# A change to a kernel

A Trainium2 kernel in raw Bass. Each change is traced through the code before it is run; then its result is given, and at the end why.

## The inputs

The reference program's inputs, by name, type and shape:

~~~text
L0_attn_x: float32 [4, 1024, 128]
L0_attn_w_q: float32 [128, 1024]
L0_attn_w_k: float32 [128, 1024]
L0_attn_w_v: float32 [128, 1024]
L0_attn_w_proj: float32 [1024, 128]
L0_attn_b_proj: float32 [128]
L0_attn_ln_gamma: float32 [128]
L0_attn_ln_beta: float32 [128]
L0_ffn_gate_w: float32 [32, 128]
L0_ffn_gate_bias: float32 [32]
L0_ffn_w_gate: float32 [32, 64, 128]
L0_ffn_w_up: float32 [32, 64, 128]
L0_ffn_w_down: float32 [32, 128, 64]
L0_ffn_sh_gate: float32 [128, 128]
L0_ffn_sh_up: float32 [128, 128]
L0_ffn_sh_down: float32 [128, 128]
L1_attn_W_qkv: float32 [128, 384]
L1_attn_b_qkv: float32 [384]
L1_attn_W_out: float32 [128, 128]
L1_attn_b_out: float32 [128]
L1_ffn_Wg: float32 [128, 8]
L1_ffn_bg: float32 [8]
L1_ffn_W1: float32 [8, 128, 512]
L1_ffn_b1: float32 [8, 512]
L1_ffn_W2: float32 [8, 512, 128]
L1_ffn_b2: float32 [8, 128]
L1_ffn_gamma: float32 [128]
L1_ffn_beta: float32 [128]
L2_attn_A_real: float32 [128]
L2_attn_A_imag: float32 [128]
L2_attn_B_real: float32 [128]
L2_attn_B_imag: float32 [128]
L2_attn_C_real: float32 [128]
L2_attn_C_imag: float32 [128]
L2_attn_D: float32 [128]
L2_ffn_w_router: float32 [128, 8]
L2_ffn_b_router: float32 [8]
L2_ffn_w1: float32 [8, 128, 512]
L2_ffn_b1: float32 [8, 512]
L2_ffn_w2: float32 [8, 512, 128]
L2_ffn_b2: float32 [8, 128]
L3_attn_Wq: float32 [128, 256]
L3_attn_bq: float32 [256]
L3_attn_Wk: float32 [128, 256]
L3_attn_bk: float32 [256]
L3_attn_Wv: float32 [128, 256]
L3_attn_bv: float32 [256]
L3_attn_Wg: float32 [128, 256]
L3_attn_bg: float32 [256]
L3_attn_Wo: float32 [256, 128]
L3_attn_bo: float32 [128]
L3_ffn_index_b: int32 [256]
L3_ffn_index_t: int32 [256]
L3_ffn_sw1: float32 [64, 128]
L3_ffn_sb1: float32 [64]
L3_ffn_sw2: float32 [64, 128]
L3_ffn_sb2: float32 [64]
L3_ffn_sw3: float32 [128, 64]
L3_ffn_sb3: float32 [128]
L3_ffn_s_ln_g: float32 [64]
L3_ffn_s_ln_b: float32 [64]
L3_ffn_sg_w: float32 [1, 128]
L3_ffn_sg_b: float32 [1]
L3_ffn_eg_w: float32 [8, 128]
L3_ffn_eg_b: float32 [8]
L3_ffn_exp_bias: float32 [8]
L3_ffn_ew1: float32 [8, 64, 128]
L3_ffn_eb1: float32 [8, 64]
L3_ffn_ew2: float32 [8, 64, 128]
L3_ffn_eb2: float32 [8, 64]
L3_ffn_ew3: float32 [8, 128, 64]
L3_ffn_eb3: float32 [8, 128]
L3_ffn_sel_ln_g: float32 [64]
L3_ffn_sel_ln_b: float32 [64]
~~~

## The kernel

This version passes the check below. Parts that the changes do not touch are left out, as marked.

~~~python
import concourse.bass as bass
from concourse import mybir
from contextlib import ExitStack
F32 = mybir.dt.float32
F16 = mybir.dt.float16
BF16 = mybir.dt.bfloat16
I32 = mybir.dt.int32
U32 = mybir.dt.uint32
ALU = mybir.AluOpType
ACT = mybir.ActivationFunctionType
AX = mybir.AxisListType
P = 128
D = 128
BATCH, SEQ = 4, 1024
TOK = BATCH * SEQ
NT = TOK // P
# ... lines 17 to 19 left out
DMA = 16
BLANK = 8
NOWHERE = 65536
ROW = D + 2
class Stage:
    def __init__(self, nc, name):
        self.nc, self.name, self.stack, self.sems = nc, name, ExitStack(), []
# ... lines 27 to 33 left out
    def sb(self, name, shape, dt=F32):
        return self.stack.enter_context(self.nc.sbuf_tensor(f"{self.name}_{name}", shape, dt))
    def ps(self, name, shape, dt=F32):
        return self.stack.enter_context(self.nc.psum_tensor(f"{self.name}_{name}", shape, dt))
    def sem(self, name):
        self.sems.append(self.nc.alloc_semaphore(f"{self.name}_{name}"))
        return self.sems[-1]
# ... lines 41 to 43 left out
    def __init__(self, eng, sem):
        self.eng, self.sem, self.n = eng, sem, 0
    def __call__(self, ins, base=0):
# ... lines 47 to 56 left out
        block = st.block()
        @block.gpsimd
        def _(pool):
            nc.gpsimd.memset(ident[:], 0.0).then_inc(cleared, 1)
            pool.wait_ge(cleared, 1)
            nc.gpsimd.affine_select(out=ident[:], in_=ident[:], compare_op=ALU.not_equal, fill=1.0, base=0,
                                    pattern=[[-1, P]], channel_multiplier=1).then_inc(made, 1)
            pool.wait_ge(made, 1)
class FirstNorm:
    NG = 4
    GT = NT // NG
    def __init__(self, st, nc, ident, x_d, x, xn, xnT, turns):
        self.nc, self.ident, self.x_d, self.x, self.xn, self.xnT, self.turns = nc, ident, x_d, x, xn, xnT, turns
        self.stats, self.moments = st.sb("stats", [P, NT, 6]), st.sb("moments", [P, NT, 2])
        self.var, self.std, self.rstd, self.shift = (st.sb(n, [P, NT]) for n in ("norm_var", "norm_std", "norm_rstd", "norm_shift"))
        self.loaded = [st.sem(f"x_in{g}") for g in range(self.NG)]
        self.step, self.var_ready, self.std_ready, self.xn_ready, self.scale_ready, self.turned, self.evacuated = (
            st.sem(n) for n in ("norm_step", "var_ready", "std_ready", "xn_ready", "scale_ready", "x_turned", "x_evacuated"))
# ... lines 75 to 78 left out
    def load(self, sp):
        for g in range(self.NG):
            sp.dma_start(self.x[:, self.own(g), :], rows(self.x_d)[:, self.own(g), :]).then_inc(self.loaded[g], DMA)
    def begin(self, dve):
        self.dve, self.link = dve, Chain(dve, self.step)
    def statistics(self, g):
        V, c = self.nc.vector, self.own(g)
# ... lines 86 to 94 left out
        V, c = self.nc.vector, self.own(g)
        self.dve.wait_ge(self.std_ready, g + 1)
        self.link(V.reciprocal(self.rstd[:, c], self.std[:, c]))
        V.scalar_tensor_tensor(out=self.shift[:, c].unsqueeze(2), in0=self.moments[:, c, 0:1], scalar=-1.0, in1=self.rstd[:, c].unsqueeze(2),
                               op0=ALU.mult, op1=ALU.mult).then_inc(self.scale_ready, 1)
    def normalise_first(self):
        V = self.nc.vector
# ... lines 102 to 125 left out
def wide_attention_stage(nc, xnT, normed_by, w_q, w_k, w_v, o_d, sums_d, inv_d, max_d, w_d):
# ... lines 127 to 141 left out
    PARTS = ((0, 0), (0, 1), (1, 0))
# ... lines 143 to 150 left out
    BLK = 32
    BLOCKS = P // BLK
# ... lines 153 to 165 left out
        w_in = prob[:].rearrange("p n h q -> p (n h q)")[:, 0:3 * SEQ].rearrange("p (n e) -> p n e", n=3)
        w_all = [esum[:].rearrange("p s c h q -> p (s c h q)")[:, part * 2 * SEQ:(part + 1) * 2 * SEQ].bitcast(F16)[:, 0:3 * SEQ]
                 .rearrange("p (n e) -> p n e", n=3) for part in range(2)]
        score = st.ps("score", [P, 2, heads, CH])
# ... lines 170 to 182 left out
        block = st.block()
# ... lines 184 to 191 left out
        def inputs():
            tokens = [(xnT[:, b * SEQ:(b + 1) * SEQ], [x[:, b * SEQ:(b + 1) * SEQ] for x in x_all], X_SCALE) for b in range(BATCH)]
            return tokens[:1] + [(w_in[:, n, :], [part[:, n, :] for part in w_all], W_SCALE) for n in range(3)] + tokens[1:]
# ... lines 195 to 592 left out
class NarrowInputs:
    HEADS, R, HG, PAIR = 16, 8, 4, 2
    NP, COL, NG, ROWS = HG // PAIR, P // HG, HEADS // HG, P // PAIR
    Q_PARTS, K_PARTS = (0, 0, 1, 1, 0, 2), (0, 1, 0, 1, 2, 0)
    KT = SEQ // P
    LOADS = 2 * len(Q_PARTS) * PAIR
    FIRST_STORES = 2 * 3 + NG
    STORES = FIRST_STORES
    def __init__(self, ctx, nc, q_d, k_d, v_d):
        self.nc, self.q_d, self.k_d, self.v_d = nc, q_d, k_d, v_d
        sb = lambda name, shape, dt: ctx.enter_context(nc.sbuf_tensor(f"narrow_{name}", shape, dt))
# ... lines 604 to 606 left out
        sem = lambda name: nc.alloc_semaphore(f"narrow_{name}")
        self.loaded, self.v_loaded = ([sem(f"{n}{s}") for s in range(2)] for n in ("loaded", "v_loaded"))
        self.filled, self.first_stored, self.stored = sem("filled"), sem("first_stored"), sem("inputs_stored")
        self.sems = [*self.loaded, *self.v_loaded, self.filled, self.first_stored, self.stored]
    def fill(self, pool):
        for n in range(self.PAIR):
            row = n * self.ROWS + self.ROWS // 2
            self.nc.gpsimd.memset(self.ke[row:row + self.ROWS // 2, :, :, :], 1.0).then_inc(self.filled, 1)
            pool.wait_ge(self.filled, n + 1)
        self.nc.gpsimd.memset(self.v[:], 1.0).then_inc(self.filled, 1)
    def load(self, sp, i, slot):
        b, g, count = i // self.NG, i % self.NG, self.HG * self.R
        for dst, src, order in ((self.qe, self.q_d, self.Q_PARTS), (self.ke, self.k_d, self.K_PARTS)):
            for blk, part in enumerate(order):
                parts = src[part][bass.ds(g * count, count), bass.ds(b * SEQ, SEQ)].rearrange("(m n r) t -> n r m t", n=self.PAIR, r=self.R)
                for n in range(self.PAIR):
                    row = n * self.ROWS + blk * self.R
                    sp.dma_start(dst[row:row + self.R, slot, :, :], parts[n]).then_inc(self.loaded[slot], DMA)
# ... lines 625 to 638 left out
def narrow_attention_stage(nc, inputs, o_d, l_d, max_d, owner_d, attention, beside):
    R, HG, PAIR, NP, COL, NG, KT = (inputs.R, inputs.HG, inputs.PAIR, inputs.NP, inputs.COL, inputs.NG, inputs.KT)
# ... lines 641 to 643 left out
    NQ = SEQ // CH
# ... lines 645 to 648 left out
    RING = 3
# ... lines 650 to 652 left out
    BLK = 32
# ... lines 654 to 659 left out
        qe, ke, v, loaded, v_loaded, LOADS = inputs.qe, inputs.ke, inputs.v, inputs.loaded, inputs.v_loaded, inputs.LOADS
# ... lines 661 to 667 left out
        score = st.ps("score", [P, RING, CH])
# ... lines 669 to 671 left out
        stored = [st.sem(f"stored{half}") for half in range(NQ)]
        peeked, maxed, merged, max_ready, scored, exped, weighed, read_out = (
            st.sem(n) for n in ("peeked", "maxed", "merged", "max_ready", "scored", "exped", "weighed", "read_out"))
        block = st.block()
        SHIFTS = PAIR
        STORES = 2 * HG
        BLOCKS = P // BLK
# ... lines 679 to 739 left out
        def _(pool):
            for c in range(NQ):
                nc.gpsimd.memset(nmax[:, c, :], 0.0).then_inc(cleared, 1)
            for half in range(NQ):
                nc.gpsimd.memset(out[:, half, 0:1], 0.0).then_inc(stored[half], 1)
            def hold(n):
                pool.wait_ge(scored, U * (n // SENDS) + LEAD + n % SENDS * (U - LEAD) // SENDS)
            job.run(pool, nc, hold)
# ... lines 748 to 855 left out
def broadcast_rows(vec, n=P):
    return vec.partition_broadcast(n)
def output_projection(nc, name, o_d, sums_d, scale, w, bias, residual, s, beside=None):
    KH = o_d.shape[0] // P
    with Stage(nc, name) as st:
        o = st.sb("o", [P, 2, KH, CH])
        wt = st.sb("wt", [P, KH, D])
        bias_b = st.sb("bias_b", [P, D])
# ... lines 864 to 867 left out
        consts, inverted, divided = (st.sem(n) for n in ("consts", "inverted", "divided"))
        o_loaded = [st.sem(f"o_loaded{n}") for n in range(2)]
        projected, summed, biased = st.sem("projected"), st.sem("summed"), st.sem("biased")
        block = st.block()
# ... lines 872 to 878 left out
        def _(pool):
            if job:
                job.run(pool, nc)
        @block.sync
        def _(sp):
# ... lines 884 to 887 left out
            def load(i, slot, first):
                if not first:
                    sp.wait_ge(projected, i - 1)
                sp.dma_start(o[:, slot, :, :], o_d.rearrange("(k p) t -> p k t", p=P)[:, :, bass.ds(i * CH, CH)]
                             ).then_inc(o_loaded[slot], DMA)
                if sums_d is not None:
                    sp.dma_start(sums[:, slot, :, :], sums_d.rearrange("(k p) t -> p k t", p=P)[:, :, bass.ds(i * CH, CH)]
                                 ).then_inc(o_loaded[slot], DMA)
# ... lines 896 to 937 left out
def project_and_route_stage(nc, ident, o_d, w, bias, s, xnT, router, router_bias, beside, gated):
    KH = o_d.shape[0] // P
    E = 32
    TURN = 4
    with Stage(nc, "out0") as st:
        o = st.sb("o", [P, 2, KH, CH])
        wt, bias_b = st.sb("wt", [P, KH, D]), st.sb("bias_b", [P, D])
        y = st.sb("y", [P, 2, TPC, D])
        wr, wT = st.sb("wr", [E, D]), st.sb("wT", [P, E])
        router_b = st.sb("router_b", [P, E])
        score, pick, tmp = (st.sb(n, [P, NT, E]) for n in ("score", "pick", "masked"))
# ... lines 949 to 952 left out
        before = st.sb("before", [P, 8, 8])
# ... lines 954 to 956 left out
        lg = st.ps("lg", [P, NT, E])
# ... lines 958 to 960 left out
        consts, projected, biased, summed = (st.sem(n) for n in ("consts", "projected", "biased", "summed"))
        o_loaded = [st.sem(f"o_loaded{n}") for n in range(2)]
        names = ("router_in", "made", "w_turned", "w_ready", "logits", "route_step", "scored", "share_ready", "share_turned", "share_copied", "share_out")
        (router_in, made, w_turned, w_ready, logits, route_step, scored, share_ready, share_turned, share_copied, share_out) = (st.sem(n) for n in names)
        gated_in = st.sem("gated_in")
        block = st.block()
# ... lines 967 to 988 left out
        def _(pool):
            nc.gpsimd.memset(before[:], 1.0).then_inc(made, 1)
            pool.wait_ge(made, 1)
            nc.gpsimd.affine_select(out=before[:], in_=before[:], compare_op=ALU.is_ge, fill=0.0, base=-1,
                                    pattern=[[1, 8], [-1, 8]], channel_multiplier=0).then_inc(made, 1)
            job.square(pool, nc)
# ... lines 995 to 1024 left out
        def _(act):
            job.root(act, nc)
            act.wait_ge(logits, 1)
            nc.scalar.activation(score[:], lg[:], ACT.Sigmoid).then_inc(scored, 1)
            for n in range(NT // TURN):
                act.wait_ge(share_turned, n + 1)
                nc.scalar.activation(share[:, n * TURN * P:(n + 1) * TURN * P], turned[:, n % 2, :], ACT.Copy).then_inc(share_copied, 1)
        @block.vector
        def _(dve):
# ... lines 1034 to 1110 left out
            for k in range(3, 8):
                job.double(dve, k)
            take(6)
            for k in range(8, job.LOG):
# ... lines 1115 to 1121 stand in the diff
    norm = s_norm or f_norm
    picks = not f_turned and f_d.shape[0] == 2 * TOK
    last_stage = x_out is not None
    with Stage(nc, name) as st:
        f = None if f_turned else st.sb("f", [P, NT, D])
# ... lines 1127 to 1131 left out
        ftp = st.ps("ftp", [P, 2, GT, D]) if f_turned else None
        tp = st.ps("tp", [P, 2, GT * P])
        consts, dve_step, f_tp = st.sem("consts"), st.sem("dve_step"), st.sem("f_tp")
        loaded = [st.sem(f"loaded{g}") for g in range(NG)]
        var_in, std_in, factors_in, normed_in, ready_in = (st.sem(f"{n}_in") for n in ("var", "std", "factors", "normed", "ready"))
# ... lines 1137 to 1142 stand in the diff
        @block.sync
        def _(sp):
            for g in range(NG):
                for j, dst in enumerate((f, f2) if picks else () if f_turned else (f,)):
                    sp.dma_start(dst[:, grp(g), :], rows(f_d[j * TOK:(j + 1) * TOK, :])[:, grp(g), :]).then_inc(loaded[g], DMA)
# ... lines 1148 to 1153 stand in the diff
                    sp.dma_start(rows(x_out)[:, grp(g), :], x[:, grp(g), :]).then_inc(stored, DMA)
                elif xn_d is not None:
                    sp.wait_ge(xn_ready, g + 1)
# ... lines 1157 to 1162 stand in the diff
            link = Chain(dve, dve_step)
            def statistics(n, src, eps, ready):
                for t in range(GT):
# ... lines 1166 to 1233 left out
        def _(pe):
            def turn_f(g):
                if g >= 2:
                    pe.wait_ge(gated, g - 1)
# ... lines 1238 to 1247 stand in the diff
                    pe.wait_ge(xn_ready, g + 1)
                    if g >= 2:
                        pe.wait_ge(evacuated, g - 1)
# ... lines 1251 to 1256 stand in the diff
                act.wait_ge(var_in, g + 1)
                nc.scalar.activation(std[:, 0, :], var[:, 0, :], ACT.Sqrt).then_inc(std_in, 1)
                act.wait_ge(factors_in, g + 1)
                for t in range(GT):
                    last = nc.scalar.activation(into(g)[:, t, :], into(g)[:, t, :], ACT.Identity, scale=rstd[:, 0, t:t + 1],
                                                bias=shift[:, 0, t:t + 1])
# ... lines 1263 to 1278 left out
            def norm_x(g):
                act.wait_ge(factors_x, g + 1)
                for t in range(GT):
                    last = nc.scalar.activation(s[:, g * GT + t, :], x[:, g * GT + t, :], ACT.Identity, scale=rstd[:, 1, t:t + 1],
                                                bias=shift[:, 1, t:t + 1])
                last.then_inc(xn_ready, 1)
            def evacuate(g):
                act.wait_ge(turned, g + 1)
                nc.scalar.activation(xnT[:, g * GT * P:(g + 1) * GT * P], tp[:, g % 2, :], ACT.Copy).then_inc(evacuated, 1)
# ... lines 1288 to 1290 left out
            for g in range(NG):
# ... lines 1292 to 1297 left out
                if not last_stage:
                    if g:
                        evacuate(g - 1)
# ... lines 1301 to 1306 stand in the diff
    def __init__(self, ctx, nc, weights, share_d):
        self.HT = 17
        self.nc, self.weights, self.share_d = nc, weights, share_d
        self.raw = ctx.enter_context(nc.sbuf_tensor("gated_raw", [P, 3, self.HT, P], F32))
        self.powers = ctx.enter_context(nc.sbuf_tensor("gated_powers", [P, SsmPowers.KEPT, SEQ], F32))
        self.stored = nc.alloc_semaphore("powers_stored")
    def load(self, sp, loaded):
# ... lines 1314 to 1321 left out
def gated_experts_stage(nc, ident, xnT, gated, fT):
    E = 32
# ... lines 1324 to 1327 left out
    PARTS = ((0, 0), (0, 1), (1, 0))
# ... lines 1329 to 1333 left out
    with Stage(nc, "experts0") as st:
# ... lines 1335 to 1348 left out
        block = st.block()
# ... lines 1350 to 1423 left out
        def _(act):
# ... lines 1425 to 1436 left out
            def high(n):
# ... lines 1438 to 1496 left out
class ExpertWeights:
    LOADS, OTHERS = 1, 2
    UNROLL = 4
    def __init__(self, ctx, nc, name, weights_d, blocks):
        self.weights_d, self.blocks = weights_d, blocks
        E, _, F = weights_d[0].shape
        sb = lambda n, shape, dt=F32: ctx.enter_context(nc.sbuf_tensor(f"{name}_{n}", shape, dt))
        self.w1, self.w2, self.b2 = sb("w1", [P, self.UNROLL, F]), sb("w2", [P, E * F]), sb("b2", [P, E * D])
        self.raw_b1, self.expert = sb("raw_b1", [E * F // P, P]), sb("expert", [1, blocks], I32)
        self.x = sb("x", [P, self.UNROLL, ROW])
    def load(self, sp, loaded):
        w2_d = self.weights_d[2]
        sp.dma_start(self.w2[:].rearrange("p (k d) -> p k d", d=D), w2_d.rearrange("e (k p) d -> p (e k) d", p=P)).then_inc(loaded, DMA)
# ... lines 1510 to 1528 left out
class RowScatter:
    def __init__(self, st, held, send_d, share_d, xs_d, weights, blank_d=None):
        self.held, self.send_d, self.share_d, self.xs_d, self.weights, self.blank_d = held, send_d, share_d, xs_d, weights, blank_d
        self.share = st.sb("share", [P, 2, NT])
        self.send = st.sb("send", [P, 2, NT], I32)
        self.rows = st.sb("sent_rows", [P, NT, ROW])
        self.loaded, self.sent, self.weights_in = st.sem("send_loaded"), st.sem("sent"), st.sem("weights_in")
# ... lines 1536 to 1540 left out
    def load(self, sp):
        sp.dma_start(self.send[:], self.send_d[:]).then_inc(self.loaded, DMA)
        sp.dma_start(self.share[:], self.share_d[:]).then_inc(self.loaded, DMA)
# ... lines 1544 to 1584 left out
class DividedProjection:
    AT = 4
    ROUNDS = NT // AT
    EARLY = 3
    def __init__(self, ctx, nc, o_d, sums_d, inv_d, scale, w, bias, s):
        self.nc, self.o_d, self.sums_d, self.inv_d, self.scale, self.w, self.bias, self.s = nc, o_d, sums_d, inv_d, scale, w, bias, s
        self.heads = sums_d.shape[0]
        assert TOK == P // self.heads * CH
        sb = lambda n, shape: ctx.enter_context(nc.sbuf_tensor(f"project_{n}", shape, F32))
        self.o, self.wt, self.bias_b = sb("o", [P, TOK]), sb("wt", [P, D]), sb("bias", [P, D])
        self.EARLY_STORES = 2 * NarrowInputs.HG * (BATCH - 1) * NarrowInputs.NG
    def within(self, st):
        self.inv, self.sums = st.sb("attn_inv", [P, NCH, CH]), st.sb("attn_sums", [P, CH])
        self.sums_in, self.inv_out, self.o_in, self.inverted, self.scaled, self.divided, self.projected, self.summed = (
            st.sem(n) for n in ("sums_in", "inv_out", "o_in", "inverted", "scaled", "divided", "proj_done", "proj_summed"))
        self.inv_in = [st.sem(f"inv_in{n}") for n in range(NCH)]
        return self
# ... lines 1602 to 1606 left out
        own = slice(0, TOK - SEQ)
# ... lines 1608 to 1610 left out
    def load(self, sp):
        own = slice(TOK - SEQ, TOK)
        sp.dma_start(self.sums[:], self.pieces(self.sums_d)).then_inc(self.sums_in, DMA)
        sp.dma_start(self.o[:, own], self.o_d[:, own]).then_inc(self.o_in, DMA)
# ... lines 1615 to 1623 left out
        V = self.nc.vector
# ... lines 1625 to 1630 left out
        own = slice(i * CH, (i + 1) * CH)
# ... lines 1632 to 1643 left out
        own = self.tiles(r)
        self.nc.vector.tensor_tensor(self.s[:, own[0]:own[-1] + 1, :], bank[:].rearrange("p (t d) -> p t d", d=D),
                                     self.bias_b[:].unsqueeze(1).to_broadcast([P, len(own), D]), ALU.add).then_inc(self.summed, 1)
def sorted_experts_stage(nc, name, ident, xs_d, weights, y_d, job=None):
    E = 8
    F = 4 * D
    FT = F // P
    UNROLL, blocks = weights.UNROLL, weights.blocks
# ... lines 1652 to 1656 left out
    with Stage(nc, name) as st:
# ... lines 1658 to 1669 left out
        stored, kept = st.sem("stored"), st.sem("kept")
        loaded, w1_in = ([st.sem(f"{n}{u}") for u in range(UNROLL)] for n in ("loaded", "w1_in"))
        if job:
            job.within(st)
        block = st.block()
# ... lines 1675 to 1722 left out
        def _(pool):
            def keep(n):
                wait_tile(pool, n, n % UNROLL)
                nc.gpsimd.tensor_copy(result[:, n, :], x[:, n % UNROLL, D:ROW].bitcast(I32)).then_inc(kept, 1)
            def send(n):
# ... lines 1728 to 1806 left out
        def _(dve):
# ... lines 1808 to 1834 left out
                iterations(dve, with_division, attention)
            else:
                iterations(dve, body)
# ... lines 1838 to 1858 stand in the diff
            st.sb(n, full) for n in ("score", "shifted", "mask", "hot", "weight", "rank", "place", "place2"))
        pair, pair2 = st.sb("pair", four), st.sb("pair2", four)
        before = st.sb("before", [P, E, E])
        earlier, ones = st.sb("earlier", [P, P]), st.sb("ones", [P, P])
# ... lines 1863 to 1865 left out
        spread = st.sb("spread", [P, E, E])
        slot, wsel = st.sb("slot", [P, 2, NT]), st.sb("wsel", [P, 2, NT])
        send_i = st.sb("send_i", [P, 2, NT], I32)
# ... lines 1869 to 1881 stand in the diff
            return parts[n][:, j, start:start + width] if start < EARLY else later.late[n][:, j, start - EARLY:start - EARLY + width]
        def values_of(start, width):
            tiles = slice(start % EARLY // P, (start % EARLY + width) // P)
# ... lines 1885 to 1899 stand in the diff
                for j, dst in enumerate((q_d, k_d)):
                    sp.wait_ge(low, 2 * CPB * (b + 1) - 1 + j)
                    for which in range(3):
                        sp.dma_start(dst[which][:, cols], part(which, j, b * SEQ, SEQ)).then_inc(done, DMA)
                sp.wait_ge(v_ready, CPB * (b + 1))
                for g in range(HEADS // GROUP):
                    sp.dma_start(v_d[g, cols, :].rearrange("(t p) e -> p t e", p=P),
                                 values_of(b * SEQ, SEQ)[:, :, g * GROUP * HD:(g + 1) * GROUP * HD]).then_inc(done, DMA)
                if b == 1:
                    sp.wait_ge(later.first_stored, DMA * later.FIRST_STORES)
# ... lines 1910 to 1925 stand in the diff
            nc.gpsimd.iota(first_i[:], [[P, blocks]], base=0, channel_multiplier=0).then_inc(built, 1)
            pool.wait_ge(built, 4)
            nc.gpsimd.affine_select(out=before[:], in_=before[:], compare_op=ALU.is_ge, fill=0.0, base=-1,
                                    pattern=[[1, E], [-1, E]], channel_multiplier=0).then_inc(built, 1)
            nc.gpsimd.affine_select(out=earlier[:], in_=earlier[:], compare_op=ALU.is_ge, fill=0.0, base=-1,
                                    pattern=[[1, P]], channel_multiplier=-1).then_inc(built, 1)
            pool.wait_ge(built, 6)
            later.fill(pool)
            for n, (dst, src) in enumerate(((send_d, send_i), (weight_d, wsel), (expert_d, owner_i))):
                pool.wait_ge(maps_ready, n + 1)
                pool.dma_start(dst[:], src[:]).then_inc(maps_stored, DMA)
            pool.wait_ge(maps_stored, 3 * DMA)
        @block.tensor
        def _(pe):
            mm = nc.tensor.matmul
            def fill(n):
                c, j = divmod(n, 3)
                if n >= SLOTS:
                    c_old, j_old = divmod(n - SLOTS, 3)
                    if j_old < 2:
                        pe.wait_ge(high, 2 * c_old + j_old + 1)
                        pe.wait_ge(rested, 2 * c_old + j_old + 1)
                    else:
                        pe.wait_ge(v_ready, c_old + 1)
                if j < 2:
                    last = mm(ps[:, n % SLOTS, :], wq[:, j * D:(j + 1) * D], xnT[:, c * CH:(c + 1) * CH], start=True, stop=True)
                else:
                    for t in range(TPC):
# ... lines 1954 to 1979 stand in the diff
        def _(act):
            def first_part(m):
                c, j = divmod(m, 2)
                act.wait_ge(filled, 3 * c + j + 1)
                nc.scalar.activation(part(0, j, c * CH, CH), ps[:, (3 * c + j) % SLOTS, :], ACT.Identity, bias=b_col[:, j:j + 1]
                                     ).then_inc(high, 1)
            def second_part(m):
# ... lines 1987 to 1999 stand in the diff
        def _(dve):
            V = nc.vector
            link = Chain(dve, route_step)
            per_tok = lambda t: over(t[:].unsqueeze(2), full)
            per_expert = lambda t: t[:].unsqueeze(1).to_broadcast(full)
            flat = lambda t: t[:].rearrange("p t i j -> p t (i j)")
            si, sj = over(score[:].unsqueeze(3), four), score[:].unsqueeze(2).to_broadcast(four)
            ranked_0, tallied_0 = ranked[:, 0, :, :], tallied[:, 0, :, :]
            def remainder(m):
                c, j = divmod(m, 2)
                dve.wait_ge(high, m + 1)
                if m >= 2:
                    dve.wait_ge(low, m - 1)
                V.scalar_tensor_tensor(out=rest[:, j, :], in0=ps[:, (3 * c + j) % SLOTS, :], scalar=b_col[:, j:j + 1],
                                       in1=part(0, j, c * CH, CH), op0=ALU.add, op1=ALU.subtract).then_inc(rested, 1)
            def third_part(m):
                c, j = divmod(m, 2)
                dve.wait_ge(middle, m + 1)
                V.tensor_tensor(part(2, j, c * CH, CH), rest[:, j, :], part(1, j, c * CH, CH), ALU.subtract).then_inc(low, 1)
            def values(c):
                dve.wait_ge(filled, 3 * c + 3)
# ... lines 2021 to 2029 stand in the diff
                dve.wait_ge(built, 6)
                dve.wait_ge(exped, 1)
                link(V.reduce_sum(red[:], score[:], AX.X))
                link(V.reciprocal(red[:], red[:]))
                link(V.tensor_tensor(score[:], score[:], per_tok(red), ALU.mult))
            def equals():
                link(V.tensor_tensor(pair2[:], sj, si, ALU.is_equal))
                link(V.tensor_tensor(flat(pair2), flat(pair2),
                                     before[:].rearrange("p i j -> p (i j)").unsqueeze(1).to_broadcast([P, NT, E * E]), ALU.mult))
            def larger():
                link(V.tensor_tensor(pair[:], sj, si, ALU.is_gt))
                link(V.tensor_tensor(flat(pair), flat(pair), flat(pair2), ALU.add))
            def ranks():
                link(V.reduce_sum(rank[:], pair[:], AX.X))
                V.tensor_scalar(mask[:], rank[:], 2.0, None, ALU.is_lt).then_inc(mask_ready, 1)
                dve.wait_ge(mask_ready, 1)
# ... lines 2046 to 2055 left out
            def places():
# ... lines 2057 to 2060 left out
                step = 1
# ... lines 2062 to 2078 left out
            def slots(a):
# ... lines 2080 to 2083 left out
                V.tensor_copy(send_i[:], slot[:]).then_inc(maps_ready, 2)
            def owners():
                link(V.tensor_tensor(past[:], over(first[0:1, :].unsqueeze(2), [1, blocks, E]),
                                     end[0:1, :].unsqueeze(1).to_broadcast([1, blocks, E]), ALU.is_ge))
                link(V.reduce_sum(owner[:], past[:], AX.X))
                link(V.tensor_scalar(owner[:], owner[:], E - 1.0, None, ALU.min))
                V.tensor_copy(owner_i[:], owner[:]).then_inc(maps_ready, 1)
            def step(m):
                if m % 2 == 1:
                    values(m // 2)
# ... lines 2094 to 2123 stand in the diff
    KEPT = 5
    STORES = 3
    def __init__(self, st, A_r, A_i, B_r, B_i, C_r, C_i, kept_d, kept, stored):
        self.vecs, self.kept_d, self.kept, self.stored = (A_r, A_i, B_r, B_i, C_r, C_i), kept_d, kept, stored
        self.par, self.cols = st.sb("par", [P, 6]), st.sb("cols", [P, 13])
        self.turns, self.turn_tmp = st.sb("turns", [P, 3, self.LOG]), st.sb("turn_tmp", [P, 3])
        self.tmp, self.tmp2 = st.sb("tmp", [P, SEQ]), st.sb("tmp2", [P, SEQ])
        self.par_in, self.step, self.squared, self.rooted, self.finished = (
            st.sem(n) for n in ("par_in", "step", "squared", "rooted", "finished"))
        self.based, self.turn_step, self.turned, self.doubled = (st.sem(n) for n in ("based", "turn_step", "turned", "doubled"))
    def load(self, sp):
        for n, vec in enumerate(self.vecs):
            sp.dma_start(self.par[:, n:n + 1], column(vec)).then_inc(self.par_in, DMA)
    def store(self, sp):
        sp.wait_ge(self.doubled, 1)
        for own in (slice(0, 2), slice(4, 5)):
# ... lines 2140 to 2146 left out
        self.dve, self.V, self.link = dve, nc.vector, Chain(dve, self.step)
        V, link = self.V, self.link
        self.r2, self.none, self.inv, self.c, self.sn, self.t, self.t2, self.r, self.wr, self.wi, self.nsn, self.nwi, self.t3 = (
            self.cols[:, n:n + 1] for n in range(13))
# ... lines 2151 to 2197 left out
        last = self.V.tensor_tensor(self.sn, self.sn, self.t, ALU.mult)
# ... lines 2199 to 2206 left out
        G, link = nc.gpsimd, Chain(pool, self.turn_step)
# ... lines 2208 to 2227 left out
        V, link, n = self.V, self.link, 1 << k
# ... lines 2229 to 2233 left out
        link(V.scalar_tensor_tensor(out=Er[:, n:2 * n], in0=Ei[:, 0:n], scalar=nsn, in1=tmp[:, 0:n], op0=ALU.mult, op1=ALU.add))
        last = V.scalar_tensor_tensor(out=Ei[:, n:2 * n], in0=Er[:, 0:n], scalar=sn, in1=tmp2[:, 0:n], op0=ALU.mult, op1=ALU.add)
# ... lines 2236 to 2241 left out
        V, link, tmp, tmp2 = self.V, self.link, self.tmp, self.tmp2
        Er, Ei, Wr, Wi = (self.kept[:, n, :] for n in range(4))
        link(V.tensor_scalar(tmp[:], Er, self.wr, None, ALU.mult))
        link(V.scalar_tensor_tensor(out=Wr, in0=Ei, scalar=self.nwi, in1=tmp[:], op0=ALU.mult, op1=ALU.add))
        link(V.tensor_scalar(tmp2[:], Ei, self.wr, None, ALU.mult))
        V.scalar_tensor_tensor(out=Wi, in0=Er, scalar=self.wi, in1=tmp2[:], op0=ALU.mult, op1=ALU.add).then_inc(self.finished, 1)
def combine_and_send_stage(nc, ident, x, s, f_d, f_norm, xnT, w, bias, blocks, xs_d, weights, powers_d, skip):
    NG = 4
    GT = NT // NG
    E = 8
    CAP = int(1.25 * TOK / E)
    FAR = float(NOWHERE)
    NZ = 4
    KEPT = SsmPowers.KEPT
    wide = [P, GT, D]
    with Stage(nc, "mix1") as st:
# ... lines 2258 to 2262 left out
        zero = st.sb("zero", [P, blocks // NZ, ROW])
        wr, bias_b = st.sb("wr", [P, E]), st.sb("bias_b", [P, E])
        each = [P, GT, E]
        score, shifted, mask, weight, keep, rank, place = (
            st.sb(n, each) for n in ("score", "shifted", "mask", "weight", "keep", "rank", "place"))
        pair, pair2 = st.sb("pair", [P, GT, E, E]), st.sb("pair2", [P, GT, E, E])
        before = st.sb("before", [P, E, E])
# ... lines 2270 to 2275 left out
        send = st.sb("send", [P, 2, NT], I32)
        owner = weights.expert[:].rearrange("a (e b) -> a e b", e=E)
        kept, dd = st.sb("kept", [P, KEPT, SEQ]), st.sb("dd", [P, 1])
# ... lines 2279 to 2283 left out
        lg = st.ps("lg", [P, 2, CH])
        tally = st.ps("tally", [P, 2, GT * E])
        loaded = [st.sem(f"loaded{g}") for g in range(NG)]
# ... lines 2287 to 2292 left out
        (made, zero_made, zeroed, owner_made, logits, shifted_ready, exped, mask_ready, counted, maps_ready, sent, weights_in) = (
            st.sem(n) for n in names)
# ... lines 2295 to 2297 left out
        block = st.block()
# ... lines 2299 to 2354 left out
        def _(dve):
# ... lines 2356 to 2358 left out
            per_expert = lambda t: t[:].unsqueeze(1).to_broadcast(each)
# ... lines 2360 to 2591 left out
class RoutedInputs:
    LOADS = 13
    def __init__(self, ctx, nc, index_b, index_t, sg_w, sg_b, eg_w, eg_b, exp_bias, ew1, eb1, ew2, eb2, ew3, eb3, ln_g, ln_b):
        sb = lambda n, shape, dt=F32: ctx.enter_context(nc.sbuf_tensor(f"chosen_{n}", shape, dt))
        self.M, E, H = index_b.shape[0] // P, 8, 64
        M, F, FT = self.M, E * H, E * H // P
# ... lines 2598 to 2613 left out
    def load(self, sp, index_in, inputs_in):
        for m in range(self.M):
            for dst, src in ((self.ib, self.index_b), (self.it, self.index_t)):
                sp.dma_start(dst[:, m:m + 1], column(src[m * P:(m + 1) * P])).then_inc(index_in, DMA)
        for dst, src in self.pairs:
            sp.dma_start(dst, src).then_inc(inputs_in, DMA)
# ... lines 2620 to 2628 left out
def linear_and_shared_stage(nc, ident, xnT, Wq, bq, Wk, bk, Wv, bv, Wg, bg, Wo, bo, s, sw1, sb1, sw2, sb2, sw3, sb3, ln_g, ln_b, f_d, chosen, xn_d):
    DH = 256
    HALF = DH // P
# ... lines 2632 to 2635 left out
    with Stage(nc, "linattn") as st:
# ... lines 2637 to 2680 left out
            def load(ready, *pairs):
                for dst, src in pairs:
                    sp.dma_start(dst, src).then_inc(ready, DMA)
# ... lines 2684 to 2826 left out
        def _(act):
# ... lines 2828 to 2840 left out
            def copy_group(g):
                act.wait_ge(z_turned, g + 1)
                nc.scalar.activation(zT[0:H, :], late[0:H, :, :].rearrange("h t p -> h (t p)"), ACT.Identity, scale=affine[:, 0:1],
                                     bias=affine[:, 1:2]).then_inc(z_copied, 1)
# ... lines 2845 to 2973 left out
def routed_ffn_stage(nc, ident, f_d, chosen):
    M = chosen.M
# ... lines 2976 to 2978 left out
    with Stage(nc, "routed") as st:
# ... lines 2980 to 2996 left out
        score = st.ps("score", [P, M, E + 1])
# ... lines 2998 to 3130 left out
def recurrent_block_kernel(nc, a, out):
    def scratch(name, shape, dt=F32):
        return nc.dram_tensor(name, shape, dt).ap()
    def inputs(prefix, names):
        return [a[prefix + n] for n in names.split()]
    xn = scratch("xn", [TOK, D])
    f = scratch("f", [TOK, D])
    BLOCKS = 2 * TOK // P + 8
    sorted_x, picked = scratch("sorted_x", [BLOCKS * P, ROW]), [scratch(f"picked{n}", [2 * TOK, D]) for n in range(2)]
    send = scratch("send", [P, 2, NT], I32)
    pick_weight, owner = scratch("pick_weight", [P, 2, NT]), scratch("owner", [1, BLOCKS], I32)
    with ExitStack() as ctx:
        ident = ctx.enter_context(nc.sbuf_tensor("identity", [P, P], F32))
        xnT = ctx.enter_context(nc.sbuf_tensor("xnT", [P, TOK], F32))
        x, s = (ctx.enter_context(nc.sbuf_tensor(n, [P, NT, D], F32)) for n in ("x", "s"))
        make_identity(nc, ident)
        def sorted_experts(layer, weights, job=None):
            sorted_experts_stage(nc, f"experts{layer}", ident, sorted_x[0:weights.blocks * P, :], weights, picked[layer - 1], job)
        o0 = scratch("o0", [8, P, TOK])
        wide_attention_stage(nc, xnT, lambda st, turns: FirstNorm(st, nc, ident, a["L0_attn_x"].rearrange("b t d -> (b t) d"), x, s, xnT, turns),
# ... lines 3151 to 3156 stand in the diff
                                    a["L0_ffn_gate_w"], a["L0_ffn_gate_bias"],
# ... lines 3158 to 3170 stand in the diff
            narrow_attention_stage(nc, first, o1, sums1, scratch("max1", [2, 2, 16, P], BF16), owner, attention,
                                   lambda st: RowScatter(st, s, send, pick_weight, sorted_x, weights, picked[1]))
            sorted_experts(1, weights, attention)
        ROOM = 5 * TOK // 4 // P
        with ExitStack() as held:
            weights = ExpertWeights(held, nc, "experts2", inputs("L2_ffn_", "w1 b1 w2 b2"), ROOM)
            combine_and_send_stage(nc, ident, x, s, picked[0], (a["L1_ffn_gamma"], a["L1_ffn_beta"], 1e-5), xnT,
                                   *inputs("L2_ffn_", "w_router b_router"), ROOM, sorted_x[0:ROOM * P, :], weights, powers,
# ... lines 3179 to 3202 left out
~~~

## The check

Each version is built for the chip and then run in the instruction-level simulator with its race detector on. The run must end, and the outputs must be finite and agree with the reference within bounds. A version can fail by a data race, a semaphore race, a deadlock, NaN or inf, wrong values, a read of memory that it has not written, or a refusal by the build. The simulator fills memory that was never written with NaN and refuses most reads of bytes that still belong to an earlier tile.

## Change 1, to the kernel above

~~~diff
--- before.py
+++ after.py
@@ -1115,7 +1115,7 @@
                 job.double(dve, k)
             job.weigh()
             take(7)
-def combine_stage(nc, name, ident, x, s, s_norm, f_d, f_turned, f_norm, x_out, xn_d, xnT):
+def combine_stage(nc, name, ident, x, s, s_norm, f_d, f_turned, f_norm, x_out, xn_d, xnT, ahead=None):
     NG = 4
     GT = NT // NG
     wide = [P, GT, D]
@@ -1137,6 +1137,8 @@
         var_x, std_x, factors_x, xn_ready = (st.sem(n) for n in ("var_x", "std_x", "factors_x", "xn_ready"))
         summed, gated, x_ready = (st.sem(n) for n in ("summed", "gated", "x_ready"))
         turned, evacuated, stored = (st.sem(n) for n in ("turned", "evacuated", "stored"))
+        if ahead:
+            ahead.within(st)
         block = st.block()
         grp = lambda g: slice(g * GT, (g + 1) * GT)
         into = lambda g: (s if s_norm else f)[:, grp(g), :]
@@ -1148,6 +1150,8 @@
                 if g == 0 and norm:
                     for t, v in zip((gamma, beta), norm[:2]):
                         sp.dma_start(t[:], broadcast_rows(v)).then_inc(consts, DMA)
+            if ahead:
+                ahead.load(sp)
             for g in range(NG):
                 if last_stage:
                     sp.wait_ge(x_ready, g + 1)
@@ -1157,6 +1161,10 @@
                     sp.dma_start(rows(xn_d)[:, grp(g), :], s[:, grp(g), :]).then_inc(stored, DMA)
             if last_stage or xn_d is not None:
                 sp.wait_ge(stored, DMA * NG)
+        if ahead:
+            @block.gpsimd
+            def _(pool):
+                ahead.fill(pool)
         @block.vector
         def _(dve):
             V = nc.vector
@@ -1238,10 +1246,18 @@
                 for t in range(GT):
                     last = nc.tensor.transpose(ftp[:, g % 2, t, :], f_d[:, (g * GT + t) * P:(g * GT + t + 1) * P], ident[:])
                 last.then_inc(f_tp, 1)
+            bank = ftp[:, 0, :, :].rearrange("p t d -> p (t d)") if ahead else None
+            def score_ahead(g):
+                if g == 0:
+                    pe.wait_ge(gated, NG - 1)
+                pe.wait_ge(evacuated, g + 1)
+                ahead.score(pe, bank, xnT, g)
             if f_turned:
                 for g in range(2):
                     turn_f(g)
             for g in range(NG):
+                if ahead and g == NG - 1:
+                    score_ahead(0)
                 if f_turned and g + 2 < NG:
                     turn_f(g + 2)
                 if not last_stage:
@@ -1251,6 +1267,9 @@
                     for t in range(GT):
                         last = nc.tensor.transpose(tp[:, g % 2, t * P:(t + 1) * P], s[:, g * GT + t, :], ident[:])
                     last.then_inc(turned, 1)
+            if ahead:
+                score_ahead(1)
+                score_ahead(2)
         @block.scalar
         def _(act):
             def first_norm(g):
@@ -1301,6 +1320,51 @@
                     norm_x(g)
             if not last_stage:
                 evacuate(NG - 1)
+            if ahead:
+                ahead.keep(act, ftp[:, 0, :, :].rearrange("p t d -> p (t d)"))
+class DispatchInputs:
+    LOADS, E, PARTS, GT = 6, 8, 4, NT // 4
+    EARLY = 3
+    def __init__(self, ctx, nc, w, bias, w_qkv, b_qkv, xs_d):
+        self.nc, self.w, self.bias, self.w_qkv, self.b_qkv, self.xs_d = nc, w, bias, w_qkv, b_qkv, xs_d
+        sb = lambda n, shape: ctx.enter_context(nc.sbuf_tensor(f"dispatch_{n}", shape, F32))
+        self.wq, self.b_col, self.bv_b = sb("wq", [P, 3 * D]), sb("b_col", [P, 2]), sb("bv_b", [P, D])
+        self.wr, self.bias_b, self.logit = sb("wr", [P, self.E]), sb("bias_b", [P, self.E]), sb("logit", [P, self.EARLY * self.GT, self.E])
+    def within(self, st):
+        self.empty = st.sb("empty", [P, self.xs_d.shape[0] // P // self.PARTS, ROW])
+        self.loaded, self.empty_made, self.emptied, self.scored, self.kept = (
+            st.sem(n) for n in ("ahead_in", "empty_made", "emptied", "ahead_scored", "ahead_kept"))
+        return self
+    def load(self, sp):
+        nc = self.nc
+        sp.dma_start(self.wr[:], self.w).then_inc(self.loaded, DMA)
+        sp.dma_start(self.bias_b[:], broadcast_rows(self.bias)).then_inc(self.loaded, DMA)
+        sp.dma_start(self.wq[:], self.w_qkv).then_inc(self.loaded, DMA)
+        for j in range(2):
+            sp.dma_start(self.b_col[:, j:j + 1], column(self.b_qkv[j * D:(j + 1) * D])).then_inc(self.loaded, DMA)
+        sp.dma_start(self.bv_b[:], broadcast_rows(self.b_qkv[2 * D:3 * D])).then_inc(self.loaded, DMA)
+        sp.wait_ge(self.empty_made, 2)
+        for n in range(self.PARTS):
+            sp.dma_start(self.xs_d.rearrange("(n p r) d -> n p (r d)", n=self.PARTS, p=P)[n], self.empty[:].rearrange("p r d -> p (r d)")
+                         ).then_inc(self.emptied, DMA)
+        sp.wait_ge(self.loaded, self.LOADS * DMA)
+        sp.wait_ge(self.emptied, self.PARTS * DMA)
+    def fill(self, pool):
+        nc = self.nc
+        nc.gpsimd.memset(self.empty[:], 0.0).then_inc(self.empty_made, 1)
+        pool.wait_ge(self.empty_made, 1)
+        nc.gpsimd.iota(self.empty[:, :, D:D + 1].bitcast(I32), [[0, self.xs_d.shape[0] // P // self.PARTS], [0, 1]], base=NOWHERE,
+                       channel_multiplier=0).then_inc(self.empty_made, 1)
+    def score(self, pe, bank, xnT, g):
+        if g == 0:
+            pe.wait_ge(self.loaded, self.LOADS * DMA)
+        for t in range(g * self.GT, (g + 1) * self.GT):
+            last = self.nc.tensor.matmul(bank[:, t * self.E:(t + 1) * self.E], xnT[:, t * P:(t + 1) * P], self.wr[:], start=True, stop=True)
+        last.then_inc(self.scored, 1)
+    def keep(self, act, bank):
+        act.wait_ge(self.scored, self.EARLY)
+        self.nc.scalar.activation(self.logit[:].rearrange("p t e -> p (t e)"), bank[:, 0:self.EARLY * self.GT * self.E], ACT.Copy
+                                  ).then_inc(self.kept, 1)
 class GatedInputs:
     LOADS = 6
     NSEL = 16
@@ -1838,21 +1902,19 @@
             finish(blocks - 1, UNROLL - 1)
 def column(vec):
     return vec.rearrange("(p a) -> p a", a=1)
-def dispatch_and_project_stage(nc, xnT, w, bias, blocks, xs_d, send_d, weight_d, expert_d, w_qkv, b_qkv, later):
+def dispatch_and_project_stage(nc, xnT, ahead, blocks, send_d, weight_d, expert_d, later):
     HEADS, HD, GROUP = 16, 8, 4
     CPB = SEQ // CH
     N = 3 * NCH
     SLOTS = 4
     E = 8
-    NZ = 4
     q_d, k_d, v_d = later.q_d, later.k_d, later.v_d
     with Stage(nc, "proj1") as st:
-        wq, b_col, bv_b = st.sb("wq", [P, 3 * D]), st.sb("b_col", [P, 2]), st.sb("bv_b", [P, D])
+        wq, b_col, bv_b, wr, bias_b = ahead.wq, ahead.b_col, ahead.bv_b, ahead.wr, ahead.bias_b
         rest = st.sb("rest", [P, 2, CH])
         EARLY = TOK - SEQ
         parts, early_v = [st.sb(f"part{n}", [P, 2, EARLY], BF16) for n in range(3)], st.sb("v", [P, EARLY // P, D])
-        zero = st.sb("zero", [P, blocks // NZ, ROW])
-        wr, bias_b = st.sb("wr", [P, E]), st.sb("bias_b", [P, E])
+        LATE = ahead.EARLY * ahead.GT
         full = [P, NT, E]
         four = [P, NT, E, E]
         score, shifted, mask, hot, weight, rank, place, place2 = (
@@ -1869,13 +1931,13 @@
         first_i, first = st.sb("first_i", [P, blocks], I32), st.sb("first", [P, blocks])
         past, owner, owner_i = st.sb("past", [1, blocks, E]), st.sb("owner", [1, blocks]), st.sb("owner_i", [1, blocks], I32)
         ps = st.ps("ps", [P, SLOTS, CH])
-        lg = st.ps("lg", [P, NT, E])
+        lg = st.ps("lg", [P, NT - LATE, E])
         ranked, tallied = st.ps("ranked", [P, 2, NT, E]), st.ps("tallied", [P, 2, NT, E])
-        names = ("w_in", "consts", "filled", "high", "rested", "middle", "low", "v_ready", "stored")
-        w_in, consts, filled, high, rested, middle, low, v_ready, stored = (st.sem(n) for n in names)
-        names = ("router_in", "built", "zero_made", "zeroed", "logits", "shifted_ready", "exped", "route_step", "mask_ready", "counted",
+        names = ("filled", "high", "rested", "middle", "low", "v_ready", "stored")
+        filled, high, rested, middle, low, v_ready, stored = (st.sem(n) for n in names)
+        names = ("built", "logits", "shifted_ready", "exped", "route_step", "mask_ready", "counted",
                  "maps_ready", "maps_stored")
-        (router_in, built, zero_made, zeroed, logits, shifted_ready, exped, route_step, mask_ready, counted, maps_ready, maps_stored) = (
+        (built, logits, shifted_ready, exped, route_step, mask_ready, counted, maps_ready, maps_stored) = (
             st.sem(n) for n in names)
         block = st.block()
         def part(n, j, start, width):
@@ -1885,15 +1947,6 @@
             return early_v[:, tiles, :] if start < EARLY else later.late_v[:, tiles, :]
         @block.sync
         def _(sp):
-            sp.dma_start(wq[:], w_qkv).then_inc(w_in, DMA)
-            for j in range(2):
-                sp.dma_start(b_col[:, j:j + 1], column(b_qkv[j * D:(j + 1) * D])).then_inc(consts, DMA)
-            sp.dma_start(bv_b[:], broadcast_rows(b_qkv[2 * D:3 * D])).then_inc(consts, DMA)
-            sp.dma_start(wr[:], w).then_inc(router_in, DMA)
-            sp.dma_start(bias_b[:], broadcast_rows(bias)).then_inc(router_in, DMA)
-            sp.wait_ge(zero_made, 2)
-            for n in range(NZ):
-                sp.dma_start(xs_d.rearrange("(n p r) d -> n p (r d)", n=NZ, p=P)[n], zero[:].rearrange("p r d -> p (r d)")).then_inc(zeroed, DMA)
             for b in range(BATCH - 1):
                 done = stored if b else later.first_stored
                 cols = slice(b * SEQ, (b + 1) * SEQ)
@@ -1910,16 +1963,11 @@
                     sp.wait_ge(later.filled, later.PAIR + 1)
                     later.load(sp, 0, 0)
                     later.load_v(sp, 0, 0)
-            sp.wait_ge(zeroed, NZ * DMA)
             sp.wait_ge(stored, DMA * (BATCH - 2) * later.STORES)
             sp.wait_ge(low, 2 * NCH)
             sp.wait_ge(v_ready, NCH)
         @block.gpsimd
         def _(pool):
-            nc.gpsimd.memset(zero[:], 0.0).then_inc(zero_made, 1)
-            pool.wait_ge(zero_made, 1)
-            nc.gpsimd.iota(zero[:, :, D:D + 1].bitcast(I32), [[0, blocks // NZ], [0, 1]], base=NOWHERE, channel_multiplier=0
-                           ).then_inc(zero_made, 1)
             nc.gpsimd.memset(before[:], 1.0).then_inc(built, 1)
             nc.gpsimd.memset(earlier[:], 1.0).then_inc(built, 1)
             nc.gpsimd.memset(ones[:], 1.0).then_inc(built, 1)
@@ -1954,26 +2002,20 @@
                         last = mm(ps[:, n % SLOTS, t * P:(t + 1) * P], xnT[:, (c * TPC + t) * P:(c * TPC + t + 1) * P],
                                   wq[:, 2 * D:3 * D], start=True, stop=True)
                 last.then_inc(filled, 1)
-            def score_tiles(h):
-                for t in range(h * NT // 4, (h + 1) * NT // 4):
-                    last = mm(lg[:, t, :], xnT[:, t * P:(t + 1) * P], wr[:], start=True, stop=True)
-                if h == 3:
-                    last.then_inc(logits, 1)
+            def score_tiles():
+                for t in range(LATE, NT):
+                    last = mm(lg[:, t - LATE, :], xnT[:, t * P:(t + 1) * P], wr[:], start=True, stop=True)
+                last.then_inc(logits, 1)
             def count():
                 pe.wait_ge(built, 6)
                 pe.wait_ge(mask_ready, 1)
                 flat = mask[:].rearrange("p t e -> p (t e)")
                 mm(ranked[:, 0, :, :].rearrange("p t e -> p (t e)"), earlier[:], flat, start=True, stop=True)
                 mm(tallied[:, 0, :, :].rearrange("p t e -> p (t e)"), ones[:], flat, start=True, stop=True).then_inc(counted, 1)
-            pe.wait_ge(w_in, DMA)
-            for n in range(3):
-                fill(n)
-            pe.wait_ge(router_in, 2 * DMA)
-            for h in range(4):
-                score_tiles(h)
-                fill(3 + h)
-            for n in range(7, N):
-                if n == 14:
+            fill(0)
+            score_tiles()
+            for n in range(1, N):
+                if n == 11:
                     count()
                 fill(n)
         @block.scalar
@@ -1987,13 +2029,12 @@
                 c, j = divmod(m, 2)
                 act.wait_ge(rested, m + 1)
                 nc.scalar.activation(part(1, j, c * CH, CH), rest[:, j, :], ACT.Copy).then_inc(middle, 1)
-            act.wait_ge(consts, 3 * DMA)
             first_part(0)
             for m in range(2 * NCH):
                 if m + 1 < 2 * NCH:
                     first_part(m + 1)
                 second_part(m)
-                if m == 4:
+                if m == 1:
                     act.wait_ge(shifted_ready, 1)
                     nc.scalar.activation(score[:], shifted[:], ACT.Exp).then_inc(exped, 1)
         @block.vector
@@ -2021,9 +2062,9 @@
                 V.tensor_tensor(values_of(c * CH, CH), ps[:, (3 * c + 2) % SLOTS, :].rearrange("p (t e) -> p t e", t=TPC),
                                 bv_b[:].unsqueeze(1).to_broadcast([P, TPC, D]), ALU.add).then_inc(v_ready, 1)
             def scores():
-                dve.wait_ge(router_in, 2 * DMA)
+                link(V.tensor_tensor(score[:, 0:LATE, :], ahead.logit[:], bias_b[:].unsqueeze(1).to_broadcast([P, LATE, E]), ALU.add))
                 dve.wait_ge(logits, 1)
-                link(V.tensor_tensor(score[:], lg[:], per_expert(bias_b), ALU.add))
+                link(V.tensor_tensor(score[:, LATE:NT, :], lg[:], bias_b[:].unsqueeze(1).to_broadcast([P, NT - LATE, E]), ALU.add))
                 link(V.reduce_max(red[:], score[:], AX.X))
                 V.tensor_tensor(shifted[:], score[:], per_tok(red), ALU.subtract).then_inc(shifted_ready, 1)
             def softmax():
@@ -2094,30 +2135,28 @@
                 if m + 1 < 2 * NCH:
                     remainder(m + 1)
                 third_part(m)
-            dve.wait_ge(consts, 3 * DMA)
             remainder(0)
-            for m in range(4):
+            step(0)
+            scores()
+            step(1)
+            softmax()
+            step(2)
+            equals()
+            step(3)
+            larger()
+            step(4)
+            ranks()
+            step(5)
+            weights()
+            for m in range(6, 9):
                 step(m)
-            scores()
-            step(4)
-            softmax()
-            step(5)
-            equals()
-            step(6)
-            larger()
-            step(7)
-            ranks()
-            step(8)
-            weights()
+            a = places()
             for m in range(9, 11):
                 step(m)
-            a = places()
-            for m in range(11, 13):
-                step(m)
             slots(a)
-            step(13)
+            step(11)
             owners()
-            for m in range(14, 16):
+            for m in range(12, 16):
                 step(m)
 class SsmPowers:
     LOG = SEQ.bit_length() - 1
@@ -3151,6 +3190,8 @@
                              *inputs("L0_attn_", "w_q w_k w_v"), o0, scratch("sums0", [2, 4, CH]),
                              scratch("inv0", [2, 4, CH]), scratch("max0", [2, 2, 8, P], BF16), scratch("w0", [2, P, 3, SEQ], F16))
         powers = scratch("powers", [P, SsmPowers.KEPT, SEQ])
+        early = ExitStack()
+        ahead = DispatchInputs(early, nc, *inputs("L1_ffn_", "Wg bg"), a["L1_attn_W_qkv"], a["L1_attn_b_qkv"], sorted_x)
         with ExitStack() as held:
             gated = GatedInputs(held, nc, inputs("L0_ffn_", "w_gate w_up w_down sh_gate sh_up sh_down"), scratch("share0", [32, TOK]))
             project_and_route_stage(nc, ident, o0.rearrange("g r t -> (g r) t"), a["L0_attn_w_proj"], a["L0_attn_b_proj"], s, xnT,
@@ -3158,13 +3199,12 @@
                                     lambda st: SsmPowers(st, *inputs("L2_attn_", "A_real A_imag B_real B_imag C_real C_imag"), powers, gated.powers, gated.stored), gated)
             fT = held.enter_context(nc.sbuf_tensor("fT", [P, TOK], F32))
             gated_experts_stage(nc, ident, xnT, gated, fT)
-            combine_stage(nc, "mix0", ident, x, s, (a["L0_attn_ln_gamma"], a["L0_attn_ln_beta"], 1e-6), fT, True, None, None, None, xnT)
+            combine_stage(nc, "mix0", ident, x, s, (a["L0_attn_ln_gamma"], a["L0_attn_ln_beta"], 1e-6), fT, True, None, None, None, xnT, ahead)
         q1, k1 = scratch("q1", [3, P, TOK], BF16), scratch("k1", [3, P, TOK], BF16)
         v1, o1, sums1 = scratch("v1", [4, TOK, 32]), scratch("o1", [P, TOK]), scratch("sums1", [16, TOK])
-        with ExitStack() as held:
+        with early as held:
             first = NarrowInputs(held, nc, q1, k1, v1)
-            dispatch_and_project_stage(nc, xnT, *inputs("L1_ffn_", "Wg bg"), BLOCKS, sorted_x, send, pick_weight, owner,
-                                       a["L1_attn_W_qkv"], a["L1_attn_b_qkv"], first)
+            dispatch_and_project_stage(nc, xnT, ahead, BLOCKS, send, pick_weight, owner, first)
             weights = ExpertWeights(held, nc, "experts1", inputs("L1_ffn_", "W1 b1 W2 b2"), BLOCKS)
             attention = DividedProjection(held, nc, o1, sums1, scratch("inv1", [16, TOK]), D ** -0.5, a["L1_attn_W_out"],
                                           a["L1_attn_b_out"], s)
~~~

### Trace

1. Hunks in order.
- `combine_stage` gains `ahead=None`. `ahead.within(st)` adds `empty` and five semaphores.
- SP gets `ahead.load(sp)`, and a new gpsimd block runs `ahead.fill(pool)`.
- PE gets `bank` (view of `ftp[:, 0]`) and `score_ahead` 0, 1, 2. ACT gets `ahead.keep`.
- New class `DispatchInputs`: `wq`, `b_col`, `bv_b`, `wr`, `bias_b`, `logit`.
- Dispatch stage: loads and zero fill removed, `lg` shrinks to NT - LATE tiles, semaphores `w_in`, `consts`, `router_in`, `zero_made`, `zeroed` removed.
- Dispatch PE order: `fill(0)`, `score_tiles()`, count at n == 11. ACT Exp moves to m == 1. DVE pieces move earlier.
- Kernel: `early` stack opened before `held`, then reused by `with early as held`.

2. PSUM in mix0. NT = 32, GT = 8. `ftp` is 2·8·128·4 = 8192 bytes, four banks. `tp` is 2·1024·4 = 8192 bytes, four banks. The score columns run from 0 to 24·8 = 192, so they lie in the first bank of `ftp` slot 0, and no new PSUM is taken. Each matmul is [128x128] by [128x8] with start and stop both true. The Trainium skill's PSUM page says a first matmul clears bits over the bank, not data; no score group stays open, so earlier columns survive.

3. Can the score overwrite turned data still being read? Slot 0 holds group 0, then group 2 (`turn_f(2)` at g = 0). Slot 1 holds groups 1 and 3. `turn_f(g)` waits `gated >= g - 1`: 1 for g = 2, which is group 0 consumed. By the same count `pe.wait_ge(gated, NG - 1)`, value 3, means groups 0, 1 and 2 are consumed. The increment line is left out, but the retained waits fix its meaning. ACT may still read group 3, but that is slot 1, banks 2 and 3. Different banks do not collide.

4. Is `xnT` ready? `evacuate(g)` writes `g*GT*P` up to `(g+1)*GT*P` and increments `evacuated`. `score_ahead(g)` waits g + 1 and reads tiles 8g to 8g+7, exactly those columns. Group 3's evacuation, which can overlap `score_ahead(2)`, writes tiles 24 to 31, which no early score reads. ACT reads `bank` only after `scored >= 3`, attached to the last matmul of each group. That closes the read.

5. Cycle in mix0? At g = 3 PE waits `gated` 3 and `evacuated` 1. PE has already issued `turn_f(2)`, `turn_f(3)` and transposes 0 to 2. ACT's `evacuate(0)` runs in its g = 1 trip and needs `turned` 1. ACT's `evacuate(2)` in trip 3 needs `turned` 3, also issued before the new wait. The printed readers of PE results need no transpose of group 3 before `gated` 3. After the loop, scores 1 and 2 need `evacuated` 2 and 3; ACT reaches these before waiting for `turned` 4. `keep` is last on ACT and needs only PE's tail. No cycle appears; DVE's internal order is left out.

6. Loads. DMAs on `loaded`: `wr`, `bias_b`, `wq`, two of `b_col`, `bv_b`: six, and `LOADS` = 6, so PE and SP wait for 96. This is the whole total, so no partial count can satisfy it. The fill chain is memset to 1, pool wait 1, iota to 2, SP wait 2. BLOCKS = 72, so `empty` is [128, 18, 130]. The rearrangement gives n = 4, p = 128, r = 18, all 9216 rows. SP waits `emptied` 64. The row-scatter stage comes later, so its target rows are settled.

7. What replaces the removed waits in dispatch? PE read `wq` after `w_in`, ACT `b_col` after `consts`, DVE `bias_b` after `router_in`. Their bytes now land before SP leaves mix0's block, by `sp.wait_ge(self.loaded, self.LOADS * DMA)`. `logit` is written by ACT as its last action with `kept`, which nobody waits on. Does the block end cover it? `evacuate(NG - 1)` likewise had no later wait, and the next stage's PE reads that part of `xnT`; so stage boundaries must cover completed engine work. The Stage exit code is left out.

8. Logit shapes. LATE = 3·8 = 24. `logit` is [128, 24, 8], 192 columns, matching `bank[:, 0:192]`. `lg` is [128, 8, 8], and `score_tiles` writes `t - LATE` from 0 to 7. DVE writes `score[:, 0:24]` and `score[:, 24:32]`, both chained, before `reduce_max`. The first add has two SBUF inputs both starting at partition 0; the second has one PSUM input. Legal.

9. PSUM offsets in dispatch: `ps` takes four banks. If tensors are packed without padding, `lg` is 8192 to 8448, `ranked[:, 0]` 8448 to 9472 and `tallied[:, 0]` 10496 to 11520. Neither matmul output crosses a bank edge (10240, 12288). With padding there are seven banks. Either way it fits, and the DVE read of `lg` precedes `count` through `mask_ready`.

10. Early trips of dispatch. PE: fill(0), scores, fills 1 to 3 free. ACT: first(0), first(1), second(0), first(2) needing `filled` 4 (n = 3), second(1) needing `rested` 2, then `shifted_ready`. DVE: remainder(0), step(0) with remainder(1) and third(0), then `scores()` raising `shifted_ready`. step(1): values(0) needs `filled` 3, remainder(2) needs `high` 3 from first(2), issued before ACT's wait; third(1) needs `middle` 2, also before it. `softmax()` then meets `exped` 1. No cycle.

11. Middle trip: PE blocks before fill(11) on `mask_ready`, raised by `ranks()` after step(4). step(4) needs remainder(5): `high` 6, hence `filled` 8 (n = 7). fill(8) waits `high`/`rested` 4; fill(9) waits `v_ready` 2, given by values(1) in step(3); fill(10) waits `high`/`rested` 5, from remainder(4) in step(3). All precede `ranks()`. `built` 6 comes from the pool, which waits on nothing from PE before that. Then `count` goes on, and step(7)'s values(3) needs `filled` 12 (n = 11), after it. `places()` follows step(8), by which time `count` is issued.

12. Last trips: `slots` after step(10), `owners` after step(11), then steps 12 to 15; m runs over 0 to 15 exactly once. Pool waits `maps_ready` 1, 2, 3 and blocks nothing that DVE needs. SP's final waits drop `zeroed` together with its DMAs.

13. Space and stacks. `early` adds 1536 + 8 + 512 + 32 + 32 + 768 = 2888 bytes, now live through experts0, narrow attention and the sorted experts. `empty` adds 9360 in mix0, where xnT, x, s, fT, `gated_raw` and `gated_powers` make about 112 KiB. The gated stack closes before `early` grows again, so nesting is last-in, first-out. The totals of the other stages cannot be formed.

14. Weighing: no fault was found. The riskiest new access is PE's score write into `ftp` slot 0, closed by `pe.wait_ge(gated, NG - 1)`. Residual risks are the 2888 bytes in stages whose totals are unseen, and the left-out DVE order in mix0. The forecast is that the version passes.

Verdict before the run: it passes the check (chance of passing: 83 in 100).

### Result

The version passed the check. It also gave the right result on a Trainium2 chip.

## Why change 1 passed

A near version failed with a data race:

~~~text
PsumBankConflict: PSUM bank conflict (core 0): Activation READ(mix0_ftp) and the earlier PE WRITE(mix0_ftp) both use PSUM bank 0, partitions 0-31, and nothing orders them: the earlier instruction is PE instruction #10286 and engine Activation is only synchronized with PE instructions through #10276.
Prior Instruction I-9011 :  PE Matmult out=[dt.float32@mix0_ftp_set+136:[[2048, 128], [1, 8]]] in=[dt.float32@dispatch_wr_set:[[8, 128], [1, 8]], dt.float32@xnT_set+2176:[[4096, 128], [1, 128]]] start_tensor_calc=True stop_tensor_calc=True tile_size=(128, 128) tile_position=(0, 0) 
[cut]
~~~

From that version to this one:

~~~diff
--- before.py
+++ after.py
@@ -1322,6 +1322,5 @@
                 evacuate(NG - 1)
             if ahead:
-                for g in range(ahead.EARLY):
-                    ahead.keep(act, ftp[:, 0, :, :].rearrange("p t d -> p (t d)"), g)
+                ahead.keep(act, ftp[:, 0, :, :].rearrange("p t d -> p (t d)"))
 class DispatchInputs:
     LOADS, E, PARTS, GT = 6, 8, 4, NT // 4
@@ -1363,8 +1362,7 @@
             last = self.nc.tensor.matmul(bank[:, t * self.E:(t + 1) * self.E], xnT[:, t * P:(t + 1) * P], self.wr[:], start=True, stop=True)
         last.then_inc(self.scored, 1)
-    def keep(self, act, bank, g):
-        act.wait_ge(self.scored, g + 1)
-        own = slice(g * self.GT, (g + 1) * self.GT)
-        self.nc.scalar.activation(self.logit[:, own, :].rearrange("p t e -> p (t e)"), bank[:, own.start * self.E:own.stop * self.E], ACT.Copy
+    def keep(self, act, bank):
+        act.wait_ge(self.scored, self.EARLY)
+        self.nc.scalar.activation(self.logit[:].rearrange("p t e -> p (t e)"), bank[:, 0:self.EARLY * self.GT * self.E], ACT.Copy
                                   ).then_inc(self.kept, 1)
 class GatedInputs:
~~~

The easiest break was ACT reading scores out of `ftp[:, 0]` while PE still writes later scores there. All three early groups share one bank: 24 tiles of 8 fp32 columns are 192 columns, 768 of the bank's 2048 bytes.

The near version called `keep` once per group with `act.wait_ge(self.scored, g + 1)`. After group 0 or 1 was counted, ACT read that group's columns while PE could be writing the next group's. The columns are disjoint, but the bank and partitions are the same. The message shows this. Its PE write is at offset 136, and 136/8 = 17, with `xnT_set+2176` = 17·128. Tile 17 belongs to group 2. The ACT read is therefore likely one of the earlier groups' reads; the message prints no operands for it.

The passing version waits `act.wait_ge(self.scored, self.EARLY)`, which is 3, before one read of all 192 columns. The third increment sits on PE's last score matmul, and no later printed PE instruction in this stage writes the bank.

The deciding rule comes from the message and from the Trainium skill's PSUM page: two engines may not access one bank and quadrant at once, whatever the columns. The earlier contents are guarded separately by `pe.wait_ge(gated, NG - 1)`. This version also gave the right result on the chip.

The trace in hindsight. The forecast was right. Step 4 decided it: "ACT reads `bank` only after `scored >= 3`" is the line that the near version lacks. The step tested it as a matter of written data, not as a shared bank, and step 14 ranked the `gated` wait as the riskiest instead.

Step 13 is false: "about 112 KiB". The six buffers are 65536 + 26112 + 20480 = 112128 bytes, or 109.5 KiB.

Steps 3, 5 and 7 rested on left-out lines: the `gated` increment, DVE's order in mix0 and the Stage exit. The build and run settle the space doubt and show no deadlock or unordered read of `logit` there.

To carry over. When one engine's results are gathered in a PSUM bank in several counted groups and another engine reads them, check that the reader waits for the last write to that bank and quadrant, not only to its own columns, or that the writer waits for the read before its next write there.
